# A change to a kernel

A Trainium2 kernel in raw Bass. Each change is traced through the code before it is run; then its result is given, and at the end why.

## The inputs

From the reference program:

~~~python
kernel_name = 'mk_decoder_preln_d1_seqx_r4_fb8ff1'
~~~

The reference program's inputs, by name, type and shape:

~~~text
x: float32 [64, 128, 256]
ctx_1024: float32 [64, 128, 256]
mask_BxSxS2_ik1: int32 [64, 128, 128]
L0_attn_w_q: float32 [256, 256]
L0_attn_w_k: float32 [256, 64]
L0_attn_w_v: float32 [256, 64]
L0_attn_w_o: float32 [256, 256]
L0_attn_g: float32 [256]
L0_xattn_Wq: float32 [1024, 256]
L0_xattn_bq: float32 [1024]
L0_xattn_Wk: float32 [1024, 256]
L0_xattn_bk: float32 [1024]
L0_xattn_Wv: float32 [1024, 256]
L0_xattn_bv: float32 [1024]
L0_xattn_Wo: float32 [256, 1024]
L0_xattn_bo: float32 [256]
L0_ffn_weight: float32 [256, 256]
L0_ffn_bias: float32 [256]
~~~

## The kernel

This version passes the check below. Parts that the changes do not touch are left out, as marked.

~~~python
from contextlib import ExitStack
import numpy as np
import concourse.bass as bass
from concourse import mybir
F32 = mybir.dt.float32
F32R = mybir.dt.float32r
BF16 = mybir.dt.bfloat16
I32 = mybir.dt.int32
ALU = mybir.AluOpType
ACT = mybir.ActivationFunctionType
AX_X = mybir.AxisListType.X
P = 128
B, S, D = 64, 128, 256
KC = D // P
PAIR = 2
UNITS = B // PAIR
HEADS, KV, DH = 16, 4, 16
DX = 1024
XC = DX // P
GROUPS = 4
W = PAIR * D
LAGS = 7
UNROLL = 4
FIRST = 8
LAST = FIRST + (UNITS - FIRST) // UNROLL * UNROLL
LN_EPS = 1e-5
RMS_EPS = float(np.finfo(np.float32).eps)
INV_SQRT_D = 1.0 / 16.0
INV_SQRT_DX = 1.0 / 32.0
FILL = -(2.0 ** 15) / INV_SQRT_DX
BLOCK = 32
NB = D // BLOCK
FP6_MAX = 7.5
MAGIC = 1.5 * 2.0 ** 20
TIE = 2.0 ** -19
EXPONENT = 0x7F800000
C_ID, C_RQ, C_RK, C_SEL, C_END = 0, P, 2 * P, 4 * P, 12 * P
FILLS = [("ffn", 6, 2), ("q", 1, 0), ("kv", 1, 1), ("mT0", 2, 3), ("ot0", 3, 2),
         ("ot1", 3, 3), ("V", 1, 0), ("G", 4, 1), ("snT", 3, 2), ("e", 4, 3), ("trc", 3, 0),
         ("pv0", 2, 1), ("mT1", 2, 2), ("wo", 3, 3), ("trx", 0, 0), ("aT", 4, 1), ("U", 3, 2),
         ("trd", 5, 3), ("pv1", 2, 0), ("au", 4, 3), ("trx2", 3, 1)]
NAMES = [name for name, _, _ in FILLS]
BANK = {name: at for name, _, at in FILLS}
PARTED = {"snT": 0, "trd": 1, "trx2": 0, "trx": 2}
class Step:
    def __init__(self, n, mod):
        self.n, self.mod = n, mod % 4
    def back(self, k):
        return Step(self.n - k, self.mod - k)
    def live(self):
        return not isinstance(self.n, int) or 0 <= self.n < UNITS
def at_least(eng, sem, n):
    if not isinstance(n, int) or n > 0:
        eng.wait_ge(sem, n)
def steps(eng, emit, score_side=None, value_side=None):
    for t in range(FIRST):
        emit(Step(t, t))
        if t == 1 and score_side is not None:
            score_side()
        if t == 2 and value_side is not None:
            value_side()
    with eng.Fori(0, (LAST - FIRST) // UNROLL) as i:
        for j in range(UNROLL):
            emit(Step(i * UNROLL + (FIRST + j), FIRST + j))
    for t in range(LAST, UNITS + LAGS - 1):
        emit(Step(t, t))
def decoder_layer(nc, x_d, ctx_d, mask_d, wq_d, wk_d, wv_d, wo_d, g_d, Wq_d, bq_d, Wk_d, bk_d,
                  Wv_d, bv_d, Wo_d, bo_d, fw_d, fb_d, const_d, out_d):
    with ExitStack() as stack:
        def sb(name, shape, dt=F32):
            return stack.enter_context(nc.sbuf_tensor(name, [P] + shape, dt))
        def sem(name):
            return stack.enter_context(nc.semaphore(name))
# ... lines 74 to 82 left out
        wo = sb("wo", [KC, D])
# ... lines 84 to 86 left out
        M_HL = sb("M_HL", [2, KC, D], F32R)
        wdT_HL = sb("wdT_HL", [2, KC, D], F32R)
        b_cols = sb("b_cols", [3, XC])
        N = sb("N", [KC, D])
# ... lines 91 to 97 left out
        fill = sb("fill", [PAIR * P])
# ... lines 99 to 101 left out
        mask = sb("mask", [2, PAIR * P], I32)
        masked = sb("masked", [2, PAIR * P], I32)
        stats = sb("stats", [3, PAIR, 6])
# ... lines 105 to 107 left out
        xn = sb("xn", [PAIR, D])
# ... lines 109 to 116 left out
        V = sb("V", [2, PAIR, KV, 2 * DH])
# ... lines 118 to 120 left out
        O = sb("O", [PAIR, 4 * P])
# ... lines 122 to 127 left out
        em = sb("em", [2, PAIR, P])
        e_top = sb("e_top", [2, PAIR])
        e_bias = sb("e_bias", [2, PAIR])
# ... lines 131 to 133 left out
        aT = sb("aT", [2, PAIR, P])
        xn2T = sb("xn2T", [2, KC, PAIR * P], F32R)
        x2b = sb("x2b", [2, PAIR, D])
# ... lines 137 to 143 left out
        xdT = sb("xdT", [2, KC, PAIR, P], F32R)
# ... lines 145 to 155 left out
        x2 = place_b[:, 0:2 * W].rearrange("p (r b n) -> p r b n", r=2, b=PAIR)
        GT, ctxT = (place_b[:, k * 2 * W:(k + 1) * 2 * W]
                    .rearrange("p (r c b n) -> p r c b n", r=2, c=KC, b=PAIR) for k in (1, 2))
        U = place_b[:, 6 * W:].rearrange("p (r b n) -> p r b n", r=2, b=PAIR)
        x1, x1b, xn2, xn3 = (place_c[:, k * 2 * W:(k + 1) * 2 * W]
                             .rearrange("p (r b n) -> p r b n", r=2, b=PAIR) for k in range(4))
        ps_s = stack.enter_context(nc.psum_tensor("ps_s", [P, GROUPS, 512], F32))
        ps_f = stack.enter_context(nc.psum_tensor("ps_f", [P, 4, 512], F32))
        def bank(name):
            return ps_f[:, BANK[name], :]
        x_in = [sem(f"x_in{r}") for r in range(4)]
        cx_in = [sem(f"cx_in{r}") for r in range(2)]
        mask_in = [sem(f"mask_in{r}") for r in range(2)]
        y_out = [sem(f"y_out{r}") for r in range(2)]
# ... lines 170 to 172 left out
        done = {f: sem(f"{f}_done") for f in NAMES}
        out = {f: sem(f"{f}_out") for f in NAMES}
        low = {f: sem(f"{f}_low") for f in PARTED}
        st_done = [sem(f"st_done{i}") for i in range(3)]
# ... lines 177 to 190 left out
        x1b_done, x2b_done = sem("x1b_done"), sem("x2b_done")
        u_sum_done, u_done = sem("u_sum_done"), sem("u_done")
        masked_done, where_done = sem("masked_done"), sem("where_done")
        e_max_done, e_bias_done = sem("e_max_done"), sem("e_bias_done")
# ... lines 195 to 205 left out
        K_ROWS = slice(0, KV * DH)
        STACK = 24 * 16 // 2
        QUANT = 6
        SET_DVE = 19
        @block.sync
        def _(sp):
            def rows(w, c):
                return w.rearrange("(c p) n -> p c n", c=c)
            def row_everywhere(v):
                return v.rearrange("(a n) -> a n", a=1).broadcast_to([P, D])
            def load_x(t):
                at_least(sp, out["wo"], t.n - 3)
                sp.dma_start(x[:, t.mod, :, :], x_u[t.n]).then_inc(x_in[t.mod], 16)
# ... lines 219 to 276 left out
        def _(pe):
# ... lines 278 to 303 left out
                                  b_cols[:, 0, j:j + 1], start=(j == 0), stop=(j == XC - 1))
                last.then_inc(set_pe, 1)
                pe.wait_ge(set_act, 4)
                pe.wait_ge(set_dve, 12)
            def value_side():
                pe.wait_ge(value_in, 16)
                pe.wait_ge(out["pv1"], 1)
                for c in range(KC):
                    for j in range(XC):
                        last = mm(ps_f[:, 1, c * D:(c + 1) * D], Wv[:, j, c * P:(c + 1) * P],
                                  WoT[:, j, :], start=(j == 0), stop=(j == XC - 1))
                last.then_inc(set_pe, 1)
                for j in range(XC):
                    last = mm(ps_f[:, 3, 0:D], b_wide[:, 1, j, :], WoT[:, j, :],
                              start=(j == 0), stop=(j == XC - 1))
                last.then_inc(set_pe, 1)
                pe.wait_ge(xd_done, 1)
                pe.wait_ge(set_dve, SET_DVE - 1)
                for c in range(KC):
                    for o in range(KC):
                        last = tr(ps_f[:, 3, c * D + o * P:c * D + (o + 1) * P],
                                  xd[:, o, c * P:(c + 1) * P], ident)
                last.then_inc(set_pe, 1)
                pe.wait_ge(set_dve, SET_DVE)
            pe.wait_ge(attn_in, 16 * 5)
            pe.wait_ge(set_dve, 6)
            def bank_free(t, name):
                n = NAMES.index(name)
                while True:
                    n -= 1
                    if n < 0:
                        n, t = n + len(FILLS), t.back(1)
                    if isinstance(t.n, int) and t.n < 0:
                        return
                    before, lag, at = FILLS[n]
                    if at == BANK[name] and t.back(lag).live():
                        at_least(pe, out[before], t.n - lag + 1)
                        return
            def transposes(t, lag, name, src, ready, count, dtype=F32):
                v = t.back(lag)
                if not v.live():
                    return
                at_least(pe, ready, count(v))
                bank_free(t, name)
                for c in range(KC):
                    for b in range(PAIR):
                        k = c * PAIR + b
                        last = tr(bank(name)[:, k * P:(k + 1) * P], src(v, b, c), ident)
                last.then_inc(done[name], 1)
            def products(t, lag, name, lhsT, w, waits):
                v = t.back(lag)
                if not v.live():
                    return
                for sm in waits:
                    at_least(pe, sm, v.n + 1)
                bank_free(t, name)
                for b in range(PAIR):
                    for c in range(KC):
                        last = mm(bank(name)[:, b * D:(b + 1) * D], lhsT(v, b, c), w[:, c, :],
                                  start=(c == 0), stop=(c == KC - 1))
                last.then_inc(done[name], 1)
            def product_of_parts(to, lhsT, rhs):
                terms = [(i, j, c) for c in range(KC) for i, j in ((0, 0), (0, 1), (1, 0))]
                for n, (i, j, c) in enumerate(terms):
                    last = mm(to, lhsT(i, c), rhs(j, c), start=(n == 0), stop=(n == len(terms) - 1))
                return last
            def scores_for_max(t, b):
                v = t.back(2)
                if not v.live():
                    return
                r = v.mod % 2
                if b == 0:
                    pe.wait_ge(stacked[r], STACK * (v.n - r) + 2 * STACK)
                for g in range(GROUPS):
                    if b == 0:
                        at_least(pe, exp_done[1], 4 * v.n - 3 + g)
                    else:
                        pe.wait_ge(exp_done[0], 4 * v.n + g + 1)
                    for ch in range(2):
                        last = mm(ps_s[:, g, ch * 256:(ch + 1) * 256], qS[:, r, g, ch, b, :],
                                  kS[:, r, g % 2, :, b, :], start=True, stop=True)
                    if g % 2 == 1:
                        last.then_inc(s1_done[b], 1)
            def transpose_max(t, b):
                v = t.back(2)
                if not v.live():
                    return
                name = f"mT{b}"
                pe.wait_ge(top_done[b], v.n + 1)
                bank_free(t, name)
                to = bank(name)[:, 0:P].bitcast(BF16)
                for ch in range(2):
                    last = tr(to[:, ch * P:(ch + 1) * P], topN[:, b, ch, :], ident_bf[:])
                last.then_inc(done[name], 1)
            def scores(t, b):
                v = t.back(2)
                if not v.live():
                    return
                r = v.mod % 2
                pe.wait_ge(out[f"mT{b}"], v.n + 1)
                for g in range(GROUPS):
                    for h in range(2):
                        to = ps_s[:, g, h * 256:(h + 1) * 256]
                        mm(to, kS[:, r, g % 2, h, b, :], qS[:, r, g, :, b, :], start=True, stop=False)
                        last = mm(to, sel[:, g, h, :], topT[:, b, :, :], start=False, stop=True)
                    last.then_inc(s2_done[b], 1)
            def weighted_values(t, b):
                v = t.back(2)
                if not v.live():
                    return
                name = f"pv{b}"
                pe.wait_ge(exp_done[b], 4 * v.n + 4)
                if b == 0:
                    pe.wait_ge(out["V"], v.n + 1)
                bank_free(t, name)
                for kv in range(KV):
                    pr = prob[:, b, kv // 2::2, kv % 2, :, :].rearrange("p g c q -> p c g q")
                    last = mm(bank(name)[32 * kv:32 * kv + 32, :], V[:, v.mod % 2, b, kv, :], pr,
                              start=True, stop=True)
                last.then_inc(done[name], 1)
            def transpose_out(t, b):
                v = t.back(3)
                if not v.live():
                    return
                name = f"ot{b}"
                pe.wait_ge(out[f"pv{b}"], v.n + 1)
                bank_free(t, name)
                for k in range(4):
                    last = tr(bank(name)[:, k * P:(k + 1) * P], O[:, b, k * P:(k + 1) * P], ident)
                last.then_inc(done[name], 1)
            def step(t):
                scores_for_max(t, 0)
                v = t.back(6)
                if v.live():
                    pe.wait_ge(low["trd"], v.n + 1)
                    bank_free(t, "ffn")
                    for b in range(PAIR):
                        last = product_of_parts(bank("ffn")[:, b * D:(b + 1) * D],
                                                lambda i, c: xdT[:, i, c, b, :],
                                                lambda j, c: wdT_HL[:, j, c, :])
                    last.then_inc(done["ffn"], 1)
                v = t.back(1)
                if v.live():
                    pe.wait_ge(low["trx"], v.n + 1)
                    bank_free(t, "q")
                    for ch in range(2):
                        last = product_of_parts(bank("q")[:, ch * 256:(ch + 1) * 256],
                                                lambda i, c: wq_HL[:, i, c, ch * P:(ch + 1) * P],
                                                lambda j, c: xnT[:, j, c, :])
                    last.then_inc(done["q"], 1)
                    bank_free(t, "kv")
                    product_of_parts(bank("kv")[:, 0:256], lambda i, c: wkv_HL[:, i, c, :],
                                     lambda j, c: xnT[:, j, c, :]).then_inc(done["kv"], 1)
                transpose_max(t, 0)
                transpose_out(t, 0)
                transpose_out(t, 1)
                scores(t, 0)
                v = t.back(1)
                if v.live():
                    pe.wait_ge(v_done, v.n + 1)
                    bank_free(t, "V")
                    for b in range(PAIR):
                        last = tr(bank("V")[:, b * P:(b + 1) * P], kvT[:, b, :], ident)
                    last.then_inc(done["V"], 1)
                v = t.back(4)
                if v.live():
                    pe.wait_ge(low["trx2"], v.n + 1)
                    bank_free(t, "G")
                    for c in range(KC):
# ... lines 473 to 477 left out
                if t.back(3).live():
                    pe.wait_ge(out["ot0"], t.n - 2)
                transposes(t, 3, "snT", lambda v, b, c: s[:, b, c * P:(c + 1) * P],
                           out["ot1"], lambda v: v.n + 1)
# ... lines 482 to 495 left out
                if v.live():
                    pe.wait_ge(low["snT"], v.n + 1)
                    bank_free(t, "wo")
                    for b in range(PAIR):
                        last = product_of_parts(bank("wo")[:, b * D:(b + 1) * D],
                                                lambda i, c: sT[:, i, c, b, :],
                                                lambda j, c: wo_HL[:, j, c, :])
                    last.then_inc(done["wo"], 1)
                scores(t, 1)
                transposes(t, 0, "trx", lambda v, b, c: xn[:, b, c * P:(c + 1) * P],
                           xn_done[0], lambda v: v.n + 1)
                v = t.back(4)
                if v.live():
                    pe.wait_ge(a_done, v.n + 1)
                    bank_free(t, "aT")
                    for b in range(PAIR):
                        last = tr(bank("aT")[:, b * P:(b + 1) * P], a[:, v.mod % 2, b, :], ident)
                    last.then_inc(done["aT"], 1)
                products(t, 3, "U", lambda v, b, c: ctxT[:, v.mod % 2, c, b, :], N, [out["trc"]])
                transposes(t, 5, "trd", lambda v, b, c: xd[:, b, c * P:(c + 1) * P],
                           xd_done, lambda v: v.n + 2)
                weighted_values(t, 1)
                v = t.back(4)
                if v.live():
                    pe.wait_ge(out["aT"], v.n + 1)
                    pe.wait_ge(out["U"], v.n + 1)
                    bank_free(t, "au")
                    for b in range(PAIR):
                        last = mm(bank("au")[:, b * D:(b + 1) * D], aT[:, v.mod % 2, b, :],
                                  U[:, v.mod % 2, b, :], start=True, stop=True)
                    last.then_inc(done["au"], 1)
                transposes(t, 3, "trx2", lambda v, b, c: xn2[:, v.mod % 2, b, c * P:(c + 1) * P],
                           xn_done[1], lambda v: v.n + 1)
            steps(pe, step, score_side, value_side)
        @block.scalar
        def _(act):
            def copy(to, src):
                return nc.scalar.activation(to, src, ACT.Copy)
            def score_side():
                for g in range(GROUPS):
                    act.wait_ge(set_pe, g + 1)
                    copy(WoT[:, 2 * g:2 * g + 2, :], ps_s[:, g, :]).then_inc(set_act, 1)
            def value_side():
                act.wait_ge(set_pe, 9)
                copy(wdT_HL[:, 0, :, :], ps_f[:, 3, :]).then_inc(set_act, 1)
                act.wait_ge(set_dve, SET_DVE)
            act.wait_ge(set_pool, 5)
            def take(t, lag, name, to, free):
                v = t.back(lag)
                if v.live():
                    act.wait_ge(done[name], v.n + 1)
                    for sm in free:
                        at_least(act, sm, v.n - 1)
                    copy(to(v.mod % 2), bank(name)).then_inc(out[name], 1)
            def take_parts(t, lag, name, to, reader):
                v = t.back(lag)
                if v.live():
                    slot = PARTED[name]
                    act.wait_ge(done[name], v.n + 1)
                    at_least(act, done[reader], v.n)
                    copy(to, bank(name))
                    if name == "snT":
                        at_least(act, low["trx2"], v.n)
                    elif name == "trx2":
                        act.wait_ge(low["snT"], v.n + 1)
                    else:
                        at_least(act, low[name], v.n)
                    copy(staged[:, slot, :], bank(name)).then_inc(out[name], 1)
            def take_max(t, b):
                v = t.back(2)
                if v.live():
                    act.wait_ge(done[f"mT{b}"], v.n + 1)
                    at_least(act, s2_done[b], 4 * v.n)
                    copy(topT[:, b, :, :], bank(f"mT{b}")[:, 0:P].bitcast(BF16))\
                        .then_inc(out[f"mT{b}"], 1)
            def exps(t, b):
                v = t.back(2)
                if v.live():
                    at_least(act, done[f"pv{b}"], v.n)
                    for g in range(GROUPS):
                        act.wait_ge(s2_done[b], 4 * v.n + g + 1)
                        nc.scalar.activation(prob[:, b, g, :, :, :], ps_s[:, g, :], ACT.Exp,
                                             scale=INV_SQRT_D).then_inc(exp_done[b], 1)
            def take_values(t, b):
                v = t.back(2)
                if v.live():
                    act.wait_ge(done[f"pv{b}"], v.n + 1)
                    at_least(act, done[f"ot{b}"], v.n)
                    copy(O[:, b, :], bank(f"pv{b}")).then_inc(out[f"pv{b}"], 1)
            def step(t):
                v = t.back(1)
                if v.live():
                    act.wait_ge(done["kv"], v.n + 1)
                    at_least(act, done["V"], v.n)
                    copy(kvT[:], bank("kv")[:, 0:256]).then_inc(v_done, 1)
                take_max(t, 0)
                if v.live():
                    r = v.mod % 2
                    at_least(act, stacked[r], STACK * (v.n - r))
                    act.wait_ge(out["q"], v.n + 1)
                    copy(qHL[:, r, 0, :, :, :], qT[:]).then_inc(high_done[0], 1)
                    act.wait_ge(out["kv"], v.n + 1)
                    copy(kHL[K_ROWS, r, 0, :, :, :], kT[K_ROWS]).then_inc(high_done[1], 1)
                exps(t, 0)
                if v.live():
                    act.wait_ge(done["V"], v.n + 1)
                    at_least(act, done["pv1"], v.n - 1)
                    copy(V[:, v.mod % 2, :, :, 0:DH],
                         bank("V")[:, 0:256].rearrange("p (b v k d) -> p b v k d", b=PAIR, v=2,
                                                       k=KV)[:, :, 1, :, :])\
# ... lines 606 to 623 left out
                        last = nc.scalar.activation(em[:, r, b, :], bank("e")[:, b * P:(b + 1) * P],
                                                    ACT.Identity, bias=u[:, r, b:b + 1])
                    last.then_inc(out["e"], 1)
                take(t, 3, "trc", lambda r: ctxT[:, r, :, :, :], [done["e"], done["U"]])
                take_max(t, 1)
                take_values(t, 0)
                exps(t, 1)
                v = t.back(4)
                if v.live():
                    r = v.mod % 2
                    act.wait_ge(e_bias_done, v.n + 1)
                    at_least(act, done["aT"], v.n - 1)
                    at_least(act, a_rec_done, v.n - 1)
                    for b in range(PAIR):
                        last = nc.scalar.activation(a[:, r, b, :], em[:, r, b, :], ACT.Exp,
                                                    scale=INV_SQRT_DX, bias=e_bias[:, r, b:b + 1],
                                                    accum_out=a_sum[:, r, b:b + 1])
                    last.then_inc(a_done, 1)
                take_parts(t, 0, "trx", xnT[:, 0, :, :], "kv")
                v = t.back(4)
                if v.live():
                    act.wait_ge(done["aT"], v.n + 1)
                    at_least(act, done["au"], v.n - 1)
                    copy(aT[:, v.mod % 2, :, :], bank("aT")[:, 0:256]).then_inc(out["aT"], 1)
                take(t, 3, "U", lambda r: U[:, r, :, :], [done["au"]])
                take_parts(t, 5, "trd", xdT[:, 0, :, :, :], "ffn")
                take_values(t, 1)
                take_parts(t, 3, "trx2", xn2T[:, 0, :, :], "G")
            steps(act, step, score_side, value_side)
        def wide(ap, shape):
            return ap.broadcast_to(shape)
        FLAT = [P, PAIR * NB, BLOCK]
        def blocks(ap):
            return ap.rearrange("p b (k j) -> p (b k) j", j=BLOCK)
        @block.vector
        def _(dve):
            V_ = nc.vector
            def block_maxima(m, src):
                V_.tensor_reduce(amax[:], blocks(src), AX_X, ALU.max,
                                 apply_absolute_value=True).then_inc(quant, 1)
            def block_scales(m):
                dve.wait_ge(quant, QUANT * m + 1)
                at_least(dve, xd_done, m)
                V_.tensor_scalar(scale[:], amax[:], float(np.float32(1 / FP6_MAX)), 1e-30,
                                 ALU.mult, ALU.max).then_inc(quant, 1)
                dve.wait_ge(quant, QUANT * m + 2)
                V_.reciprocal(inv_scale[:], scale[:]).then_inc(quant, 1)
            def power_below(m):
                dve.wait_ge(quo_done, m + 1)
                V_.tensor_scalar(step_c[:].bitcast(I32), quo[:].bitcast(I32), EXPONENT, None,
                                 ALU.bitwise_and).then_inc(quant, 1)
            def grid_step(m):
                dve.wait_ge(quant, QUANT * m + 4)
                V_.tensor_scalar(step_c[:], step_c[:], 1.0, MAGIC, ALU.max, ALU.mult)\
                    .then_inc(quant, 1)
            def round_to_step(m):
                dve.wait_ge(quant, QUANT * m + 5)
                V_.scalar_tensor_tensor(rnd[:], quo[:], -TIE, step_c[:], ALU.add, ALU.add)\
                    .then_inc(quant, 1)
            def split(w_, parts, n):
                V_.tensor_copy(parts[:, 0, :, :], w_).then_inc(set_dve, 1)
                dve.wait_ge(set_dve, n)
                V_.tensor_tensor(parts[:, 1, :, :], w_, parts[:, 0, :, :].bitcast(F32), ALU.subtract)\
                    .then_inc(set_dve, 1)
# ... lines 688 to 701 left out
            def value_side():
                dve.wait_ge(rest_in, 16 * 4)
                block_maxima(0, fw[:])
                block_scales(0)
                for c in range(KC):
                    V_.tensor_tensor(wo[:, c, c * P:(c + 1) * P], wo[:, c, c * P:(c + 1) * P], ident,
                                     ALU.add).then_inc(set_dve, 1)
                power_below(0)
                grid_step(0)
                round_to_step(0)
                dve.wait_ge(set_dve, 14)
                split(wo[:], wo_HL, 15)
                dve.wait_ge(set_pe, 7)
                V_.tensor_copy(N[:], ps_f[:, 1, :]).then_inc(set_dve, 1)
                dve.wait_ge(set_pe, 8)
                V_.tensor_tensor(y_bias[:], ps_f[:, 3, 0:D], y_bias[:], ALU.add).then_inc(set_dve, 1)
                dve.wait_ge(set_act, 5)
                V_.tensor_tensor(wdT_HL[:, 1, :, :],
                                 ps_f[:, 3, :].rearrange("p (c n) -> p c n", c=KC),
                                 wdT_HL[:, 0, :, :].bitcast(F32), ALU.subtract).then_inc(set_dve, 1)
                dve.wait_ge(set_dve, SET_DVE)
            dve.wait_ge(attn_in, 16 * 5)
            for w_ in (wq, wkv):
                V_.tensor_tensor(w_[:], w_[:], wide(g_col[:].unsqueeze(2), [P, KC, w_.shape[2]]),
                                 ALU.mult).then_inc(set_dve, 1)
            dve.wait_ge(set_dve, 2)
            split(wq[:], wq_HL, 3)
            split(wkv[:], wkv_HL, 5)
            dve.wait_ge(set_pool, 5)
            def carry_wait():
                V_.tensor_copy(carrier[:, 0:1], carrier[:, 1:2])
            def start_moments(n, src):
                for b in range(PAIR):
                    V_.bn_stats(stats[:, n, b, :], src[:, b, :]).then_inc(st_done[n], 1)
            def finish_moments(n, v, factor, eps):
                dve.wait_ge(st_done[n], 2 * v.n + 2)
                carry_wait()
                r = v.mod % 2
                for b in range(PAIR):
                    V_.bn_aggr(mv[:, n, r, b, :], stats[:, n, b, :]).then_inc(mv_done[n], 1)
                dve.wait_ge(mv_done[n], 2 * v.n + 2)
                V_.tensor_scalar(var[:, n, r, :], mv[:, n, r, :, 1], factor, eps, ALU.mult, ALU.add)\
                    .then_inc(var_done[n], 1)
            def normalise(n, v, src, to):
                r = v.mod % 2
                dve.wait_ge(rstd_done[n], v.n + 1)
                for b in range(PAIR):
                    last = V_.tensor_scalar(to[:, b, :], src[:, b, :], mv[:, n, r, b, 0:1],
                                            rstd[:, n, r, b:b + 1], ALU.subtract, ALU.mult)
                last.then_inc(xn_done[n], 1)
            def maxima(t, b):
                v = t.back(2)
                if not v.live():
                    return
                for k in range(2):
                    dve.wait_ge(s1_done[b], 2 * v.n + k + 1)
                    V_.tensor_reduce(top[:, b, 2 * k:2 * k + 2, :, :],
                                     ps_s[:, 2 * k:2 * k + 2, :].rearrange("p g (h k) -> p g h k", h=4),
                                     AX_X, ALU.max).then_inc(max_done[b], 1)
                dve.wait_ge(max_done[b], 2 * v.n + 2)
                at_least(dve, done[f"mT{b}"], v.n)
                part = topN[:, b, :, :].rearrange("p c (g v two) -> p g c v two", g=GROUPS, two=2)
                V_.tensor_copy(part[:, :, :, 0:2, 0], top[:, b, :, :, :]).then_inc(hi_done[b], 1)
                dve.wait_ge(hi_done[b], v.n + 1)
                V_.tensor_tensor(part[:, :, :, 0:2, 1], top[:, b, :, :, :], part[:, :, :, 0:2, 0],
                                 ALU.subtract).then_inc(top_done[b], 1)
            def divide_by_sums(t, b):
                v = t.back(3)
                if not v.live():
                    return
                name = f"ot{b}"
                heads = bank(name).rearrange("p (h d) -> p h d", d=2 * DH)
                dve.wait_ge(done[name], v.n + 1)
                V_.reciprocal(O_rec[:, b, :].unsqueeze(2), heads[:, :, DH:DH + 1]).then_inc(rec_done, 1)
                at_least(dve, done["snT"], v.n)
                dve.wait_ge(rec_done, 2 * v.n + b + 1)
                V_.tensor_tensor(s[:, b, :].rearrange("p (h d) -> p h d", d=DH), heads[:, :, 0:DH],
                                 wide(O_rec[:, b, :].unsqueeze(2), [P, HEADS, DH]), ALU.mult)\
                    .then_inc(out[name], 1)
            def step(t):
                maxima(t, 0)
                v = t.back(6)
                if v.live():
                    r = v.mod % 2
                    dve.wait_ge(done["ffn"], v.n + 1)
                    dve.wait_ge(x2b_done, v.n + 1)
                    at_least(dve, y_out[r], 8 * (v.n - r))
                    V_.tensor_tensor(y[:, r, :, :], bank("ffn"), x2b[:, r, :, :], ALU.add)\
                        .then_inc(out["ffn"], 1)
                v = t.back(1)
                if v.live():
                    at_least(dve, low_done[0], v.n)
                    dve.wait_ge(done["q"], v.n + 1)
                    V_.tensor_tensor(qT[:].rearrange("p c b n -> p (c b) n"),
                                     bank("q").rearrange("p (k n) -> p k n", n=P),
                                     wide(rope_q.unsqueeze(1), [P, 4, P]), ALU.mult)\
                        .then_inc(out["q"], 1)
                w = t.back(5)
                if w.live():
                    dve.wait_ge(out["au"], w.n + 1)
                    start_moments(2, x2[:, w.mod % 2, :, :])
                    finish_moments(2, w, 1.0, LN_EPS)
                if v.live():
                    at_least(dve, low_done[1], v.n)
                    dve.wait_ge(v_done, v.n + 1)
                    V_.tensor_tensor(kT[K_ROWS],
                                     wide(bank("kv")[K_ROWS, 0:256].rearrange("p (b n) -> p b n", b=PAIR)
                                          .unsqueeze(1), [KV * DH, 2, PAIR, P]),
                                     wide(rope_k[K_ROWS].unsqueeze(2), [KV * DH, 2, PAIR, P]), ALU.mult)\
                        .then_inc(out["kv"], 1)
                divide_by_sums(t, 0)
                divide_by_sums(t, 1)
                if w.live():
                    normalise(2, w, x2[:, w.mod % 2, :, :], xn3[:, w.mod % 2, :, :])
                if w.live():
                    dve.wait_ge(xn_done[2], w.n + 1)
                    block_maxima(w.n + 1, xn3[:, w.mod % 2, :, :])
                if t.live():
                    dve.wait_ge(x_in[t.mod], 4 * (t.n - t.mod) + 16)
                    for b in range(PAIR):
                        V_.bn_stats(stats[:, 0, b, :], x[:, t.mod, b, :]).then_inc(st_done[0], 1)
                if w.live():
                    block_scales(w.n + 1)
                if t.live():
                    finish_moments(0, t, 1.0 + RMS_EPS, LN_EPS * RMS_EPS)
                maxima(t, 1)
                if t.live():
                    at_least(dve, done["trx"], t.n)
                    normalise(0, t, x[:, t.mod, :, :], xn[:])
                if w.live():
                    power_below(w.n + 1)
                v = t.back(4)
                if v.live():
                    r = v.mod % 2
                    dve.wait_ge(mask_in[r], 8 * (v.n - r) + 16)
                    V_.tensor_scalar(masked[:, r, :], mask[:, r, :], 0, None, ALU.is_equal)\
                        .then_inc(masked_done, 1)
                if w.live():
                    grid_step(w.n + 1)
                if w.live():
                    round_to_step(w.n + 1)
                if v.live():
                    dve.wait_ge(out["e"], v.n + 1)
                    dve.wait_ge(masked_done, v.n + 1)
                    carry_wait()
                    V_.copy_predicated(em[:, r, :, :], masked[:, r, :].rearrange("p (b t) -> p b t", b=PAIR),
                                       fill[:].rearrange("p (b t) -> p b t", b=PAIR))\
                        .then_inc(where_done, 1)
                if v.live():
                    dve.wait_ge(where_done, v.n + 1)
                    V_.tensor_reduce(e_top[:, r, :], em[:, r, :, :], AX_X, ALU.max)\
                        .then_inc(e_max_done, 1)
                w = t.back(3)
                if w.live():
                    q = w.mod % 2
                    dve.wait_ge(done["wo"], w.n + 1)
                    at_least(dve, x1b_done, w.n - 1)
                    V_.tensor_tensor(x1[:, q, :, :], bank("wo"), x[:, w.mod, :, :], ALU.add)\
                        .then_inc(out["wo"], 1)
                if w.live():
                    dve.wait_ge(out["wo"], w.n + 1)
                    start_moments(1, x1[:, q, :, :])
                if v.live():
                    dve.wait_ge(e_max_done, v.n + 1)
                    V_.tensor_scalar(e_bias[:, r, :], e_top[:, r, :], -INV_SQRT_DX, None, ALU.mult)\
                        .then_inc(e_bias_done, 1)
                if w.live():
                    finish_moments(1, w, 1.0, LN_EPS)
                v = t.back(3)
                if v.live():
                    r = v.mod % 2
                    at_least(dve, done["trx2"], v.n - 1)
# ... lines 874 to 891 left out
                if v.live():
                    dve.wait_ge(done["au"], v.n + 1)
                    dve.wait_ge(a_rec_done, v.n + 1)
                    dve.wait_ge(x1b_done, v.n + 1)
                    at_least(dve, x2b_done, v.n - 1)
                    for b in range(PAIR):
                        last = V_.scalar_tensor_tensor(x2[:, r, b, :], bank("au")[:, b * D:(b + 1) * D],
                                                       a_rec[:, r, b:b + 1], x1b[:, r, b, :],
                                                       ALU.mult, ALU.add)
                    last.then_inc(out["au"], 1)
            steps(dve, step, score_side, value_side)
        @block.gpsimd
        def _(pool):
            G_ = nc.gpsimd
# ... lines 906 to 911 left out
            def to_quotients(m, src):
                pool.wait_ge(quant, QUANT * m + 3)
                G_.tensor_tensor(quo[:], blocks(src), wide(inv_scale[:].unsqueeze(2), FLAT),
                                 ALU.mult).then_inc(quo_done, 1)
            def to_values(m, to):
                pool.wait_ge(quant, QUANT * m + 6)
                G_.tensor_tensor(rnd[:], rnd[:], step_c[:], ALU.subtract).then_inc(rnd_done, 1)
                pool.wait_ge(rnd_done, m + 1)
                G_.tensor_tensor(blocks(to), rnd[:], wide(scale[:].unsqueeze(2), FLAT),
                                 ALU.mult).then_inc(xd_done, 1)
            def value_side():
                pool.wait_ge(rest_in, 16 * 4)
                to_quotients(0, fw[:])
                to_values(0, xd[:])
                pool.wait_ge(set_dve, SET_DVE)
            def root(n, v):
                if v.live():
                    r = v.mod % 2
                    pool.wait_ge(var_done[n], v.n + 1)
                    at_least(pool, xn_done[n], v.n - 1)
                    G_.tensor_tensor(rstd[:, n, r, :], var[:, n, r, :], minus_half[:], ALU.pow)\
                        .then_inc(rstd_done[n], 1)
            def take_low(t, lag, name, parts):
                v = t.back(lag)
                if v.live():
                    pool.wait_ge(out[name], v.n + 1)
                    G_.tensor_tensor(parts[1], staged[:, PARTED[name], :], parts[0].bitcast(F32),
                                     ALU.subtract).then_inc(low[name], 1)
            def by_part(ap, pattern):
                return [ap[:, part].rearrange(pattern) for part in range(2)]
# ... lines 942 to 945 left out
            def step(t):
                root(2, t.back(5))
                v = t.back(1)
                if v.live():
                    r = v.mod % 2
                    for n, (full, parts, rows) in enumerate(((qT, qHL, slice(0, P)), (kT, kHL, K_ROWS))):
                        pool.wait_ge(high_done[n], v.n + 1)
                        G_.tensor_tensor(parts[rows, r, 1, :, :, :], full[rows],
                                         parts[rows, r, 0, :, :, :].bitcast(F32), ALU.subtract)\
                            .then_inc(low_done[n], 1)
                v = t.back(5)
                if v.live():
                    r = v.mod % 2
                    at_least(pool, out["ffn"], v.n - 1)
                    G_.tensor_tensor(x2b[:, r, :, :], x2[:, r, :, :],
                                     wide(f_bias[:].unsqueeze(1), [P, PAIR, D]), ALU.add)\
                        .then_inc(x2b_done, 1)
                    to_quotients(v.n + 1, xn3[:, v.mod % 2, :, :])
                root(0, t)
                take_low(t, 3, "snT", sT_parts)
                if v.live():
                    at_least(pool, done["trd"], v.n)
                    to_values(v.n + 1, xd[:])
                v = t.back(3)
                root(1, v)
                take_low(t, 0, "trx", xnT_parts)
                if v.live():
                    r = v.mod % 2
                    at_least(pool, out["au"], v.n - 1)
                    G_.tensor_tensor(x1b[:, r, :, :], x1[:, r, :, :],
                                     wide(y_bias[:].unsqueeze(1), [P, PAIR, D]), ALU.add)\
                        .then_inc(x1b_done, 1)
                take_low(t, 5, "trd", xdT_parts)
                take_low(t, 3, "trx2", xn2T_parts)
            steps(pool, step, value_side=value_side)
def shape_constants():
# ... lines 982 to 987 left out
    rows = np.tile(rope.T, (P // DH, 1))
# ... lines 989 to 999 left out
_INS = ["x", "ctx_1024", "mask_BxSxS2_ik1", "L0_attn_w_q", "L0_attn_w_k", "L0_attn_w_v", "L0_attn_w_o",
        "L0_attn_g", "L0_xattn_Wq", "L0_xattn_bq", "L0_xattn_Wk", "L0_xattn_bk", "L0_xattn_Wv",
        "L0_xattn_bv", "L0_xattn_Wo", "L0_xattn_bo", "L0_ffn_weight", "L0_ffn_bias"]
def kernel(**inputs):
# ... lines 1004 to 1007 left out
    for name in _INS:
        arr = np.ascontiguousarray(inputs[name])
        arrays[f"in_{name}"] = arr
        args.append(nc.dram_tensor(f"in_{name}", arr.shape, mybir.dt.from_np(arr.dtype),
                                   kind="ExternalInput").ap())
    arrays["in_const"] = shape_constants()
    args.append(nc.dram_tensor("in_const", (P, C_END), F32, kind="ExternalInput").ap())
    out = nc.dram_tensor("out", (B, S, D), F32, kind="ExternalOutput").ap()
# ... lines 1016 to 1019 left out
~~~

## The check

Each version is built for the chip and then run in the instruction-level simulator with its race detector on. The run must end, and the outputs must be finite and agree with the reference within bounds. A version can fail by a data race, a semaphore race, a deadlock, NaN or inf, wrong values, a read of memory that it has not written, or a refusal by the build. The simulator fills memory that was never written with NaN and refuses most reads of bytes that still belong to an earlier tile.

## Change 1, to the kernel above

~~~diff
--- before.py
+++ after.py
@@ -35,10 +35,10 @@
 TIE = 2.0 ** -19
 EXPONENT = 0x7F800000
 C_ID, C_RQ, C_RK, C_SEL, C_END = 0, P, 2 * P, 4 * P, 12 * P
-FILLS = [("ffn", 6, 2), ("q", 1, 0), ("kv", 1, 1), ("mT0", 2, 3), ("ot0", 3, 2),
-         ("ot1", 3, 3), ("V", 1, 0), ("G", 4, 1), ("snT", 3, 2), ("e", 4, 3), ("trc", 3, 0),
-         ("pv0", 2, 1), ("mT1", 2, 2), ("wo", 3, 3), ("trx", 0, 0), ("aT", 4, 1), ("U", 3, 2),
-         ("trd", 5, 3), ("pv1", 2, 0), ("au", 4, 3), ("trx2", 3, 1)]
+FILLS = [("q", 1, 3), ("kv", 1, 0), ("ffn", 6, 1), ("ot0", 3, 2), ("ot1", 3, 3),
+         ("mT0", 2, 0), ("V", 1, 1), ("G", 4, 2), ("snT", 3, 3), ("e", 4, 1), ("trc", 3, 0),
+         ("pv0", 2, 2), ("mT1", 2, 3), ("wo", 3, 1), ("U", 3, 3), ("trx", 0, 0), ("aT", 4, 1),
+         ("trd", 5, 2), ("pv1", 2, 0), ("au", 4, 2), ("trx2", 3, 1)]
 NAMES = [name for name, _, _ in FILLS]
 BANK = {name: at for name, _, at in FILLS}
 PARTED = {"snT": 0, "trd": 1, "trx2": 0, "trx": 2}
@@ -307,7 +307,8 @@
                 pe.wait_ge(set_dve, 12)
             def value_side():
                 pe.wait_ge(value_in, 16)
-                pe.wait_ge(out["pv1"], 1)
+                pe.wait_ge(out["V"], 2)
+                pe.wait_ge(out["mT1"], 1)
                 for c in range(KC):
                     for j in range(XC):
                         last = mm(ps_f[:, 1, c * D:(c + 1) * D], Wv[:, j, c * P:(c + 1) * P],
@@ -432,16 +433,6 @@
                     last = tr(bank(name)[:, k * P:(k + 1) * P], O[:, b, k * P:(k + 1) * P], ident)
                 last.then_inc(done[name], 1)
             def step(t):
-                scores_for_max(t, 0)
-                v = t.back(6)
-                if v.live():
-                    pe.wait_ge(low["trd"], v.n + 1)
-                    bank_free(t, "ffn")
-                    for b in range(PAIR):
-                        last = product_of_parts(bank("ffn")[:, b * D:(b + 1) * D],
-                                                lambda i, c: xdT[:, i, c, b, :],
-                                                lambda j, c: wdT_HL[:, j, c, :])
-                    last.then_inc(done["ffn"], 1)
                 v = t.back(1)
                 if v.live():
                     pe.wait_ge(low["trx"], v.n + 1)
@@ -454,9 +445,19 @@
                     bank_free(t, "kv")
                     product_of_parts(bank("kv")[:, 0:256], lambda i, c: wkv_HL[:, i, c, :],
                                      lambda j, c: xnT[:, j, c, :]).then_inc(done["kv"], 1)
-                transpose_max(t, 0)
+                scores_for_max(t, 0)
+                v = t.back(6)
+                if v.live():
+                    pe.wait_ge(low["trd"], v.n + 1)
+                    bank_free(t, "ffn")
+                    for b in range(PAIR):
+                        last = product_of_parts(bank("ffn")[:, b * D:(b + 1) * D],
+                                                lambda i, c: xdT[:, i, c, b, :],
+                                                lambda j, c: wdT_HL[:, j, c, :])
+                    last.then_inc(done["ffn"], 1)
                 transpose_out(t, 0)
                 transpose_out(t, 1)
+                transpose_max(t, 0)
                 scores(t, 0)
                 v = t.back(1)
                 if v.live():
@@ -502,6 +503,7 @@
                                                 lambda j, c: wo_HL[:, j, c, :])
                     last.then_inc(done["wo"], 1)
                 scores(t, 1)
+                products(t, 3, "U", lambda v, b, c: ctxT[:, v.mod % 2, c, b, :], N, [out["trc"]])
                 transposes(t, 0, "trx", lambda v, b, c: xn[:, b, c * P:(c + 1) * P],
                            xn_done[0], lambda v: v.n + 1)
                 v = t.back(4)
@@ -511,7 +513,6 @@
                     for b in range(PAIR):
                         last = tr(bank("aT")[:, b * P:(b + 1) * P], a[:, v.mod % 2, b, :], ident)
                     last.then_inc(done["aT"], 1)
-                products(t, 3, "U", lambda v, b, c: ctxT[:, v.mod % 2, c, b, :], N, [out["trc"]])
                 transposes(t, 5, "trd", lambda v, b, c: xd[:, b, c * P:(c + 1) * P],
                            xd_done, lambda v: v.n + 2)
                 weighted_values(t, 1)
@@ -588,7 +589,6 @@
                     act.wait_ge(done["kv"], v.n + 1)
                     at_least(act, done["V"], v.n)
                     copy(kvT[:], bank("kv")[:, 0:256]).then_inc(v_done, 1)
-                take_max(t, 0)
                 if v.live():
                     r = v.mod % 2
                     at_least(act, stacked[r], STACK * (v.n - r))
@@ -596,6 +596,7 @@
                     copy(qHL[:, r, 0, :, :, :], qT[:]).then_inc(high_done[0], 1)
                     act.wait_ge(out["kv"], v.n + 1)
                     copy(kHL[K_ROWS, r, 0, :, :, :], kT[K_ROWS]).then_inc(high_done[1], 1)
+                take_max(t, 0)
                 exps(t, 0)
                 if v.live():
                     act.wait_ge(done["V"], v.n + 1)
@@ -627,7 +628,6 @@
                 take(t, 3, "trc", lambda r: ctxT[:, r, :, :, :], [done["e"], done["U"]])
                 take_max(t, 1)
                 take_values(t, 0)
-                exps(t, 1)
                 v = t.back(4)
                 if v.live():
                     r = v.mod % 2
@@ -639,13 +639,14 @@
                                                     scale=INV_SQRT_DX, bias=e_bias[:, r, b:b + 1],
                                                     accum_out=a_sum[:, r, b:b + 1])
                     last.then_inc(a_done, 1)
+                exps(t, 1)
+                take(t, 3, "U", lambda r: U[:, r, :, :], [done["au"]])
                 take_parts(t, 0, "trx", xnT[:, 0, :, :], "kv")
                 v = t.back(4)
                 if v.live():
                     act.wait_ge(done["aT"], v.n + 1)
                     at_least(act, done["au"], v.n - 1)
                     copy(aT[:, v.mod % 2, :, :], bank("aT")[:, 0:256]).then_inc(out["aT"], 1)
-                take(t, 3, "U", lambda r: U[:, r, :, :], [done["au"]])
                 take_parts(t, 5, "trd", xdT[:, 0, :, :, :], "ffn")
                 take_values(t, 1)
                 take_parts(t, 3, "trx2", xn2T[:, 0, :, :], "G")
@@ -779,15 +780,11 @@
                                  wide(O_rec[:, b, :].unsqueeze(2), [P, HEADS, DH]), ALU.mult)\
                     .then_inc(out[name], 1)
             def step(t):
-                maxima(t, 0)
-                v = t.back(6)
-                if v.live():
-                    r = v.mod % 2
-                    dve.wait_ge(done["ffn"], v.n + 1)
-                    dve.wait_ge(x2b_done, v.n + 1)
-                    at_least(dve, y_out[r], 8 * (v.n - r))
-                    V_.tensor_tensor(y[:, r, :, :], bank("ffn"), x2b[:, r, :, :], ALU.add)\
-                        .then_inc(out["ffn"], 1)
+                w = t.back(5)
+                if w.live():
+                    dve.wait_ge(out["au"], w.n + 1)
+                    start_moments(2, x2[:, w.mod % 2, :, :])
+                    finish_moments(2, w, 1.0, LN_EPS)
                 v = t.back(1)
                 if v.live():
                     at_least(dve, low_done[0], v.n)
@@ -796,11 +793,6 @@
                                      bank("q").rearrange("p (k n) -> p k n", n=P),
                                      wide(rope_q.unsqueeze(1), [P, 4, P]), ALU.mult)\
                         .then_inc(out["q"], 1)
-                w = t.back(5)
-                if w.live():
-                    dve.wait_ge(out["au"], w.n + 1)
-                    start_moments(2, x2[:, w.mod % 2, :, :])
-                    finish_moments(2, w, 1.0, LN_EPS)
                 if v.live():
                     at_least(dve, low_done[1], v.n)
                     dve.wait_ge(v_done, v.n + 1)
@@ -809,6 +801,15 @@
                                           .unsqueeze(1), [KV * DH, 2, PAIR, P]),
                                      wide(rope_k[K_ROWS].unsqueeze(2), [KV * DH, 2, PAIR, P]), ALU.mult)\
                         .then_inc(out["kv"], 1)
+                maxima(t, 0)
+                v = t.back(6)
+                if v.live():
+                    r = v.mod % 2
+                    dve.wait_ge(done["ffn"], v.n + 1)
+                    dve.wait_ge(x2b_done, v.n + 1)
+                    at_least(dve, y_out[r], 8 * (v.n - r))
+                    V_.tensor_tensor(y[:, r, :, :], bank("ffn"), x2b[:, r, :, :], ALU.add)\
+                        .then_inc(out["ffn"], 1)
                 divide_by_sums(t, 0)
                 divide_by_sums(t, 1)
                 if w.live():
@@ -816,30 +817,15 @@
                 if w.live():
                     dve.wait_ge(xn_done[2], w.n + 1)
                     block_maxima(w.n + 1, xn3[:, w.mod % 2, :, :])
-                if t.live():
-                    dve.wait_ge(x_in[t.mod], 4 * (t.n - t.mod) + 16)
-                    for b in range(PAIR):
-                        V_.bn_stats(stats[:, 0, b, :], x[:, t.mod, b, :]).then_inc(st_done[0], 1)
                 if w.live():
                     block_scales(w.n + 1)
-                if t.live():
-                    finish_moments(0, t, 1.0 + RMS_EPS, LN_EPS * RMS_EPS)
-                maxima(t, 1)
-                if t.live():
-                    at_least(dve, done["trx"], t.n)
-                    normalise(0, t, x[:, t.mod, :, :], xn[:])
-                if w.live():
-                    power_below(w.n + 1)
                 v = t.back(4)
                 if v.live():
                     r = v.mod % 2
                     dve.wait_ge(mask_in[r], 8 * (v.n - r) + 16)
                     V_.tensor_scalar(masked[:, r, :], mask[:, r, :], 0, None, ALU.is_equal)\
                         .then_inc(masked_done, 1)
-                if w.live():
-                    grid_step(w.n + 1)
-                if w.live():
-                    round_to_step(w.n + 1)
+                maxima(t, 1)
                 if v.live():
                     dve.wait_ge(out["e"], v.n + 1)
                     dve.wait_ge(masked_done, v.n + 1)
@@ -847,10 +833,28 @@
                     V_.copy_predicated(em[:, r, :, :], masked[:, r, :].rearrange("p (b t) -> p b t", b=PAIR),
                                        fill[:].rearrange("p (b t) -> p b t", b=PAIR))\
                         .then_inc(where_done, 1)
+                if t.live():
+                    dve.wait_ge(x_in[t.mod], 4 * (t.n - t.mod) + 16)
+                    for b in range(PAIR):
+                        V_.bn_stats(stats[:, 0, b, :], x[:, t.mod, b, :]).then_inc(st_done[0], 1)
                 if v.live():
                     dve.wait_ge(where_done, v.n + 1)
                     V_.tensor_reduce(e_top[:, r, :], em[:, r, :, :], AX_X, ALU.max)\
                         .then_inc(e_max_done, 1)
+                if t.live():
+                    finish_moments(0, t, 1.0 + RMS_EPS, LN_EPS * RMS_EPS)
+                if v.live():
+                    dve.wait_ge(e_max_done, v.n + 1)
+                    V_.tensor_scalar(e_bias[:, r, :], e_top[:, r, :], -INV_SQRT_DX, None, ALU.mult)\
+                        .then_inc(e_bias_done, 1)
+                if w.live():
+                    power_below(w.n + 1)
+                    grid_step(w.n + 1)
+                if t.live():
+                    at_least(dve, done["trx"], t.n)
+                    normalise(0, t, x[:, t.mod, :, :], xn[:])
+                if w.live():
+                    round_to_step(w.n + 1)
                 w = t.back(3)
                 if w.live():
                     q = w.mod % 2
@@ -861,10 +865,6 @@
                 if w.live():
                     dve.wait_ge(out["wo"], w.n + 1)
                     start_moments(1, x1[:, q, :, :])
-                if v.live():
-                    dve.wait_ge(e_max_done, v.n + 1)
-                    V_.tensor_scalar(e_bias[:, r, :], e_top[:, r, :], -INV_SQRT_DX, None, ALU.mult)\
-                        .then_inc(e_bias_done, 1)
                 if w.live():
                     finish_moments(1, w, 1.0, LN_EPS)
                 v = t.back(3)
~~~

### Trace

1. Hunks in order.
- `FILLS`: new order and banks, e.g. `q` 3, `kv` 0, `ffn` 1, `mT0` 0, `V` 1, `G` 2, `U` 3, `trd` 2, `au` 2.
- PE `value_side`: `out["pv1"]`>=1 becomes `out["V"]`>=2 and `out["mT1"]`>=1.
- PE `step`: `q` and `kv` go first, `mT0` follows `ot1`, `U` goes before `trx`.
- ACT: `take_max(t, 0)` follows the high copies; `exps(t, 1)` follows the `a` exponentials; `U` goes before `trx`.
- DVE: moments 2 go first, `maxima(t, 0)` and the `y` sum follow `kT`, `maxima(t, 1)` precedes `copy_predicated`, and the unit-t moments, `e_bias` and rounding are interleaved.

2. Does the list match PE's issue order? Printed PE order is q, kv, ffn, ot0, ot1, mT0, V, G, snT, (lines 482 to 495), wo, U, trx, aT, trd, pv1, au, trx2. The list agrees, and leaves e, trc, pv0, mT1 for the unseen span in their former relative order. `bank_free` therefore walks real predecessors.

3. Bank chains, middle step t=10.
- Bank 3: q(9) waits `out["U"]`>=7; ot1(7) waits `out["q"]`>=10; snT(7), mT1(8), U(7) follow in turn.
- Bank 0: kv(9) waits `out["pv1"]`>=8; mT0(8) waits `out["kv"]`>=10; then trc(7), trx(10), pv1(8).
- Bank 1: ffn(4) waits `out["trx2"]`>=7; then V(9), e(6), wo(7), aT(6), trx2(7).
- Bank 2: ot0(7) waits `out["au"]`>=6; then G(6), pv0(8), trd(5), au(6).
The Trainium skill's PSUM page says any two engines on one bank and quadrant collide, even two readers. Bank `kv` has ACT and DVE readers: DVE waits `v_done`, incremented by ACT's copy, so they are apart.

4. First trips. At t=2 the live users of bank 1 end with V(1); those of bank 3 are q(1), then mT1(0), while U(-1) is not live. The two new waits cover exactly these. The setup readers end before `pe.wait_ge(set_dve, SET_DVE)`, DVE having waited `set_act`>=5. Step 3's q(2) is safe.

5. Could `score_side` meet q(0) in bank 3 or V(0) in bank 1? Its bank choices are partly left out. PE has passed trx(1), which needs `xn_done[0]`>=2, later on DVE than q(0)'s read. ACT's V(0) read precedes its four `set_act` increments. Nothing printed conflicts.

6. Is there a cycle at the start of a step? DVE needs `out["au"]`>=w+1, its own work at t-1. It then takes q and kv, which PE issues first, and `kT` needs `v_done`, ACT's first item. `maxima(t, 0)` needs `stacked` for unit t-2 and `exp_done[1]` from t-1. ACT's `take_max` needs `out["q"]`, `out["kv"]` and `done["mT0"]`, all reachable. V waits for `out["ffn"]`, whose y sum follows those maxima and needs x2b from pool step t-1. No cycle.

7. Later in the step: ACT's `a` needs `e_bias_done`, now ahead of exps 1. DVE reaches it after maxima 1, `out["e"]`, x(t) and self-contained moments; none needs exps 1 or wo. Pool's root 0 needs `var_done[0]`, now after `out["e"]`; low snT follows, then wo. PE issued e before wo, so this closes. Rounding now follows `normalise(0, t)`, which needs root 0, issued by pool before `to_values`. trd then gets `xd_done`>=t-3. The x(t) load waits only `out["wo"]`>=t-3, finished at t-1; the rest of SP's order is left out.

8. Does moving the quantisation expose `quo`, `rnd`, `step_c` or `scale`? `block_scales(m)` waits `xd_done`>=m, so pool has finished the previous values. `power_below` waits `quo_done`>=m+1; the grid waits 6m+4, the rounding 6m+5. The `quant` increments keep their order.

9. U and ctxT: PE U waits `out["trc"]`, ACT's earlier item. The U[r] write waits `done["au"]`>=v-1, which covers unit v-2. `done["U"]` still guards ctxT.

10. Python variables: in DVE, r is set for back(4) before the mask and remains so through `e_bias`; w stays back(5) until after `round_to_step`. In ACT, v is still back(1) after `take_max(t, 0)`. PE reassigns v before V and before aT.

11. Tail: at t=37, ffn(31) skips dead entries back to ffn(30) at t=36 and waits `out["ffn"]`>=31. In the loop, t.n>=8 exceeds the deepest reach of 7. Moments 2 read x2 after `out["au"]`; pool's x2b read stays behind root 2.

12. The riskiest new access is setup's write of banks 1 and 3 after step 2; `pe.wait_ge(out["V"], 2)` and `pe.wait_ge(out["mT1"], 1)` close it. No printed fault remains, only the unseen spans. A pass is expected.

Verdict before the run: it passes the check (chance of passing: 87 in 100).

### Result

The version passed the check.

## Why change 1 passed

A near version failed with a data race:

~~~text
RaceCondition: Single-core race (core 0)
READ(masked) without proper synchronization with prior op WRITE(masked) which is DVE instruction #1790, but this READ is only synchronized with DVE instructions through #1788.
Prior Instruction I-5840 : DVE TensorScalarPtr wait:S[mask_in0]>=256 out=[dt.int32@masked_set:[[512, 128], [1, 256]]] in=[dt.int32@mask_set:[[512, 128], [1, 256]], 0] op0=AluOpType.is_equal reverse0=False op1=AluOpType.bypass reverse1=False apply_transpose=False is_tensor_scalar_addr=False is_scalar_tensor_tensor=False is_tensor_tensor_scan=False negate_second_output=False  update:S[masked_done]++1
[cut]
~~~

From that version to this one:

~~~diff
--- before.py
+++ after.py
@@ -829,4 +829,5 @@
                 if v.live():
                     dve.wait_ge(out["e"], v.n + 1)
+                    dve.wait_ge(masked_done, v.n + 1)
                     carry_wait()
                     V_.copy_predicated(em[:, r, :, :], masked[:, r, :].rearrange("p (b t) -> p b t", b=PAIR),
~~~

The easiest break is `masked`: DVE writes it and then reads it in `copy_predicated`. The change moves `grid_step` and `round_to_step` out from between them and puts `maxima(t, 1)` there. In a middle trip the waits in those maxima cover the write incidentally. They vanish when `t.back(2)` is dead.

The near version's message shows this. `S[mask_in0]>=256` is `8 * (v.n - r) + 16` with r=0 and v.n=30, so t=34 and `t.back(2)` is 32, not live. `maxima(t, 1)` returns at once. `out["e"]` is an ACT increment for the Identity activation that writes `em` and says nothing of the new mask. The last DVE self-wait is likely the one in `block_scales` before the reciprocal, which fits "through #1788" against write #1790.

The one differing line, `dve.wait_ge(masked_done, v.n + 1)`, asks for 31 there and names that write. The kernel before the change has it too. The deciding rule fits the message: with no explicit drain between them, a DVE read needs a semaphore covering the earlier DVE write. The Trainium skill's VectorE page agrees that the DRAIN after every DVE op does not make it safe, though it measured one intervening DVE op as enough, and `carry_wait()` is one. The near version on a chip: not run.

The bank moves hold because `FILLS` matches the printed PE order.

The trace in hindsight. The deciding work is steps 2 to 4: list order, bank chains and the two setup waits recount correctly. The gap is `masked`: step 10 follows only `r` past it, and step 7 passes over it without testing the write against `copy_predicated`; step 11 treats the tail but not t=34 and 35, where `maxima(t, 1)` is dead while `t.back(4)` lives. Step 12 names the setup writes as riskiest, which hold, but the near run shows the mask pair was just as exposed. Steps 2, 5, 7 and 12 leaned on left-out lines (482 to 495, `score_side`, SP's order); the pass settles those doubts for the simulator only.

To carry over. When DVE work is moved between a write and a same-engine read, check that the read has its own wait on that write, and recheck it in tail steps where the work in between is no longer live.
